# A change to a kernel

A Trainium2 kernel in raw Bass. Each change is traced through the code before it is run; then its result is given, and at the end why.

## The kernel

This version passes the check below. Parts that the changes do not touch are left out, as marked.

~~~python
from contextlib import ExitStack
from itertools import zip_longest
import concourse.bass as bass
from concourse import mybir
from concourse.alu_op_type import AluOpType as ALU
F32 = mybir.dt.float32
BF16 = mybir.dt.bfloat16
I32 = mybir.dt.int32
ACT = mybir.ActivationFunctionType
AX_X = mybir.AxisListType.X
P = 128
DM = 256
T = 256
TC = T // P
FC = DM // P
# ... lines 16 to 21 left out
N_EXP = 64
TOP = 6
CAP = 96
FF = 128
SHARED = 512
BIG = 1e30
LAMBDA_INIT = 0.8 - 0.6
def past(b, n):
    return True if not isinstance(b, int) else b >= n
def opens(a):
    return isinstance(a.n, int) and a.n == 0
def held(eng, count):
    if isinstance(count, int):
        return count
    register = eng.alloc_register()
    eng.reg_mov(register, count)
    return register
# ... lines 39 to 41 left out
        base = (at - lag) % 3
        self.slot = (base + shift) % 3
        self.turn = (self.n - base) // 3 if isinstance(t, int) else None
        self.on = not isinstance(t, int) or 0 <= self.n < n_batches
# ... lines 46 to 48 left out
def run_stage(eng, step, n_batches, lags, shift, begin):
    first = next(f for f in range(lags + 3, lags + 6) if (n_batches - f) % 3 == 0)
    for t in range(begin, first):
        whole(step(lambda lag, t=t: At(t, t, lag, n_batches, shift)))
    with eng.Fori(0, (n_batches - first) // 3) as i:
        for r in range(3):
            def at_lag(lag, r=r):
                a = At(i * 3 + (first + r), first + r, lag, n_batches, shift)
                a.turn = i + (first + r - lag - (first + r - lag) % 3) // 3
                return a
            whole(step(at_lag))
def run_both(eng, self_step, cross_step, n_batches, self_lags, cross_lags):
    shift = n_batches % 3
    run_stage(eng, self_step, n_batches, self_lags, 0, 0)
    for t in range(self_lags):
        ending = self_step(lambda lag, t=n_batches + t: At(t, t, lag, n_batches, 0))
        opening = cross_step(lambda lag, t=t: At(t, t, lag, n_batches, shift))
        for _ in zip_longest(ending, opening):
            pass
# ... lines 68 to 74 stand in the diff
    RM = RK + NP
    SCALE = HD ** -0.5
# ... lines 77 to 79 left out
    N_TOK = n_batches * T
    STACK_LOADS = []
    for is_q in (True, False):
        part_of = [pair[0 if is_q else 1] for pair in PAIRS]
        at = 0
# ... lines 85 to 99 left out
    KEYS = ctxT_in.shape[1]
    E = 2
    D = HD // E
    NGR = 8
# ... lines 104 to 108 left out
    QW, KW = E * T, E * KEYS
# ... lines 110 to 116 stand in the diff
        at = 0
        while at < len(part_of):
            n_run = 1
            while at + n_run < len(part_of) and part_of[at + n_run] == part_of[at] + n_run:
# ... lines 121 to 130 left out
    with ExitStack() as ctx:
        def sb(label, shape, dt=F32):
            return ctx.enter_context(nc.sbuf_tensor(f"att_{label}", shape, dt))
        sems = []
        def sem(label):
            sems.append(nc.alloc_semaphore(f"att_{label}"))
            return sems[-1]
# ... lines 138 to 142 left out
        p_k = ctx.enter_context(nc.psum_tensor("self_p_k", [P, 512], F32))
# ... lines 144 to 150 left out
        o_bias = sb("o_bias", [P, TC, DM])
# ... lines 152 to 158 stand in the diff
        qkb = sb("qkb", [P, 2, 2, T])
# ... lines 160 to 191 left out
        e_bias = sb("cross_e_bias", [P, TC, N_EXP])
        lam_in = sb("cross_lam_in", [P, 4, 8])
        lam_pr = sb("cross_lam_pr", [P, 2, 8])
# ... lines 195 to 206 stand in the diff
        cqk = qk[:, :, :, :].rearrange("p z c n -> p (z c n)")[:, 0:QW + KW]
# ... lines 208 to 224 left out
        x2T = sb("cross_x2T", [P, 3, FC, T])
        gate_e = sb("cross_gate_e", [P, TC, N_EXP])
        gate_1 = sb("cross_gate_1", [P, TC, N_EXP])
        gate = sb("cross_gate", [P, TC, N_EXP])
        gate_b = sb("cross_gate_b", [P, TC, N_EXP + 2])
# ... lines 230 to 251 stand in the diff
        s_pj = sem("projection_in_psum")
# ... lines 253 to 285 left out
        s_y = sem("y_ready")
# ... lines 287 to 293 stand in the diff
        c_x = [sem(f"cross_x_loaded{p}") for p in range(3)]
# ... lines 295 to 318 left out
        c_exp = sem("cross_probs_ready")
# ... lines 320 to 337 left out
        c_lg = sem("cross_logits_in_psum")
# ... lines 339 to 356 stand in the diff
        block = ctx.enter_context(nc.Block())
        @block.sync
        def _(sp):
# ... lines 360 to 374 left out
            def cross_loads():
                loads = [(w_q[:, :, :, :].rearrange("p f c m -> p f (c m)"), CW["q"].rearrange("(f p) m -> p f m", p=P)),
                         (w_k[:, :, :, :].rearrange("p f c m -> p f (c m)"), CW["k"].rearrange("(f p) m -> p f m", p=P)),
                         (cb_proj[:, :], CW["proj_bias"]),
# ... lines 379 to 385 stand in the diff
                for dst, src in loads:
                    sp.dma_start(dst, src).then_inc(c_wts, 16)
                assert len(loads) == C_N_LOADS
            def step(at_lag):
                X, A, B, M, S, O, R = (at_lag(lag) for lag in range(7))
                if X.on:
                    if past(X.n, 3):
                        sp.wait_ge(s_vp, X.n - 2)
                    sp.dma_start(xT[:, X.slot, :, :], xT_rows[X.n]).then_inc(s_x[X.slot], 16)
# ... lines 395 to 400 left out
                if B.on:
# ... lines 402 to 408 left out
                    for is_q, row, src_row, m in STACK_LOADS:
                        stack, src = (q_stack, q_src) if is_q else (k_stack, k_src)
                        sp.dma_start(stack[row:row + m, B.slot, :], src[src_row:src_row + m, :])\
                          .then_inc(s_st[B.slot], 16)
                if R.on:
                    sp.wait_ge(s_yb, R.n + 1)
                    sp.dma_start(res_rows[R.n], y_res[:, R.slot, :, :]).then_inc(s_bst[R.slot], 16)
                    if opens(R):
# ... lines 417 to 424 stand in the diff
                        sp.dma_start(rows[O.n], zeros[:, :, :]).then_inc(s_zero, 16)
# ... lines 426 to 444 left out
            def cross_step(at_lag):
                X, A, B, M, S, R, Q = (at_lag(lag) for lag in (0, 1, 2, 3, 4, 6, 7))
# ... lines 447 to 467 left out
                if B.on:
# ... lines 469 to 475 left out
                    for e in range(E):
                        q_src = cq_dram[B.slot][e].rearrange("t (d h) n -> (t d) (h n)", h=NH)
                        k_src = ck_dram[B.slot][e].rearrange("t (d h) n -> (t d) (h n)", h=NH)
                        for is_q, row, src_row, m in C_STACK_LOADS:
                            stack, src, n = (q_stack, q_src, T) if is_q else (k_stack, k_src, KEYS)
# ... lines 481 to 485 left out
                if R.on:
                    sp.wait_ge(c_r2, R.n + 1)
                    sp.dma_start(yT_out[R.n], x2T[:, R.slot, :, :]).then_inc(c_tst[R.slot], 16)
# ... lines 489 to 493 left out
                                     cnmaxT[k * E * NH:(k + 1) * E * NH, M.slot, :]).then_inc(c_mr[M.slot], 16)
# ... lines 495 to 500 stand in the diff
                    sp.wait_ge(c_wts, 16)
                    sp.wait_ge(c_lo, n_lo)
                    if past(A.n, 3):
                        sp.wait_ge(c_st[A.slot], 16 * C_N_ST * A.turn)
# ... lines 505 to 510 left out
            sp.wait_ge(s_zero, 16 * len(moe) * (n_batches + 1))
# ... lines 512 to 514 left out
            for p in range(3):
# ... lines 516 to 521 stand in the diff
            def scores(S, g):
                if g or past(S.n, 1):
                    pe.wait_ge(s_exp, NG * S.n + g)
                if g == 0:
                    pe.wait_ge(s_mr[S.slot], 16 * NP * (S.turn + 1))
# ... lines 527 to 756 left out
            def cross_step(at_lag):
# ... lines 758 to 764 left out
                if opens(A):
                    pe.wait_ge(c_wts, 16 * C_N_LOADS)
                    pe.wait_ge(c_init, C_N_INIT)
# ... lines 768 to 774 stand in the diff
                        pe.wait_ge(c_v, 2 * (A.n - 1))
# ... lines 776 to 841 left out
                if B.on:
# ... lines 843 to 849 stand in the diff
                    mm.then_inc(c_vp, 1)
# ... lines 851 to 879 left out
                if M.on:
                    n_nmp = held(pe, M.n + 1)
                    pe.wait_ge(c_init, C_N_INIT)
                    pe.wait_ge(c_nmp, n_nmp)
# ... lines 884 to 890 stand in the diff
# ... lines 891 to 913 left out
                if R.on:
# ... lines 915 to 931 stand in the diff
            run_both(pe, step, cross_step, n_batches, LAGS, C_LAGS)
        @block.scalar
        def _(act):
            act.wait_ge(s_wp, 48)
            act.activation(identb[:, :], ident[:, :], ACT.Copy).then_inc(s_init, 1)
            def exp(S, g):
# ... lines 938 to 940 left out
                act.activation(probs[:, g % 4, :], p_sc[:, :, :].rearrange("p b n -> p (b n)"), ACT.Exp,
                               scale=SCALE).then_inc(s_exp, 1)
# ... lines 943 to 1053 left out
            def cross_step(at_lag):
# ... lines 1055 to 1069 left out
                if R.on:
                    act.wait_ge(c_sh, R.n + 1)
                    if past(R.n, 3):
                        act.wait_ge(c_stored[R.slot], 16 * R.turn)
# ... lines 1074 to 1077 left out
                    for c in range(TC):
                        ins = act.activation(y_sb[:, R.slot, c, :], y_sum[:, c, :], ACT.Identity,
                                             bias=shift[:, c:c + 1], scale=crstd[:, c:c + 1])
                    ins.then_inc(c_y, 1)
                if A.on and not shared(A):
                    copy_k(A)
# ... lines 1084 to 1091 stand in the diff
                if R.on:
                    act.wait_ge(c_r2p, R.n + 1)
                    if past(R.n, 3):
                        act.wait_ge(c_lg, R.n - 2)
                        act.wait_ge(c_tst[R.slot], 16 * R.turn)
                    act.activation(x2T[:, R.slot, :, :].rearrange("p f n -> p (f n)"), p_q[:, :], ACT.Copy).then_inc(c_r2, 1)
# ... lines 1098 to 1167 left out
        def _(dve):
# ... lines 1169 to 1290 left out
            def choose(R):
                c = 5 * R.n
                n_biased = held(dve, c + 3)
                dve.wait_ge(c_init, C_N_INIT)
                dve.wait_ge(c_gc, n_biased)
                for tc in range(TC):
                    ins = dve.max(top_v[:, tc, :], gate_b[:, tc, :])
                ins.then_inc(c_gc, 1)
                n_top = held(dve, c + 4)
                dve.wait_ge(c_init, C_N_INIT)
                dve.wait_ge(c_gc, n_top)
                for tc in range(TC):
                    ins = dve.match_replace(without[:, tc, :], top_v[:, tc, :], gate_b[:, tc, :], -BIG)
                ins.then_inc(c_gc, 1)
# ... lines 1305 to 1311 stand in the diff
                dve.wait_ge(c_mask, Q.n + 1)
                dve.tensor_tensor(gate_m[:, :, :], gate[:, :, :], mask[:, :, :], ALU.mult).then_inc(c_gm, 1)
                dve.wait_ge(c_gm, c + 1)
                dve.tensor_reduce(gate_s[:, :], gate_m[:, :, :], AX_X, ALU.add).then_inc(c_gm, 1)
                dve.wait_ge(c_gm, c + 2)
                dve.tensor_scalar(gate_s1[:, :], gate_s[:, :], 1e-20, None, ALU.add).then_inc(c_gm, 1)
# ... lines 1318 to 1320 left out
                if past(Q.n, 3):
                    dve.wait_ge(c_pst[Q.slot], 16 * Q.turn)
                for tc in range(TC):
# ... lines 1324 to 1364 stand in the diff
                if M.on:
# ... lines 1366 to 1374 left out
                if S.on:
# ... lines 1376 to 1392 stand in the diff
                    dve.wait_ge(c_red, NGR * (M.n + 1))
# ... lines 1394 to 1417 left out
                if O.on:
                    dve.wait_ge(c_out, O.n + 1)
                    dve.wait_ge(c_res_in[O.slot], 16 * (O.turn + 1))
# ... lines 1421 to 1424 left out
                    dve.tensor_tensor(y_sum[:, :, :].rearrange("p c n -> p (c n)"), p_q[:, :],
                                      x_res[:, O.slot, :, :].rearrange("p c n -> p (c n)"), ALU.add).then_inc(c_sum, 1)
                yield
                if B.on:
                    cross_reduce(B, 2)
# ... lines 1430 to 1436 stand in the diff
                    for c in range(TC):
                        dve.bn_stats(cstats[:, c, :], y_sum[:, c, :]).then_inc(c_ln, 1)
                    n_stats = held(dve, base + 2)
                    dve.wait_ge(c_init, C_N_INIT)
# ... lines 1441 to 1444 left out
                        dve.bn_aggr(cmv[:, c, :], cstats[:, c, :]).then_inc(c_ln, 1)
# ... lines 1446 to 1452 stand in the diff
            def step(at_lag):
                A, O, R = (at_lag(lag) for lag in (1, 5, 6))
                if opens(O):
                    pool.wait_ge(s_wts, 16 * N_LOADS)
                    pool.wait_ge(s_init, N_INIT)
                if R.on:
                    pool.wait_ge(s_y, R.n + 1)
                    if past(R.n, 3):
                        pool.wait_ge(s_bst[R.slot], 16 * R.turn)
# ... lines 1462 to 1491 left out
                if O.on:
# ... lines 1493 to 1497 left out
                    pool.tensor_scalar(var_eps[:, :], mv[:, :, 1], EPS, None, ALU.add).then_inc(s_ve, 1)
# ... lines 1499 to 1501 left out
                if A.on:
                    pool.wait_ge(s_mid, A.n + 1)
                    pool.tensor_tensor(parts[:, :, 2, :, :].rearrange("p z c n -> p z (c n)"),
# ... lines 1505 to 1569 stand in the diff
                    pool.wait_ge(c_ln, n_mv)
                    if past(O.n, 1):
                        pool.wait_ge(c_y, n_y)
                    pool.tensor_scalar(cvar_eps[:, :], cmv[:, :, 1], EPS, None, ALU.add).then_inc(c_ve, 1)
                    pool.tensor_scalar(neg_mean[:, :], cmv[:, :, 0], -1.0, None, ALU.mult).then_inc(c_ve, 1)
                    n_ve = held(pool, 2 * (O.n + 1))
                    pool.wait_ge(c_init, C_N_INIT)
                    pool.wait_ge(c_ve, n_ve)
# ... lines 1578 to 1599 stand in the diff
    ROW = DM + N_EXP
    SK = SHARED // P
    NF = n_batches // 2
# ... lines 1603 to 1617 stand in the diff
    finish_at = {u: f for f, u in enumerate(FINISH)}
    scale_at = {u + 2: f for f, u in enumerate(FINISH)}
    store_at = {u + 3: f for f, u in enumerate(FINISH)}
    x_rows = x2.rearrange("(b c p) d -> b p c d", p=P, c=TC)
# ... lines 1622 to 1625 left out
    with ExitStack() as ctx:
        def sb(label, shape, dt=F32):
            return ctx.enter_context(nc.sbuf_tensor(f"ffn_{label}", shape, dt))
        def sem(label):
            return outer.enter_context(nc.semaphore(f"ffn_{label}"))
        def bank(label):
            return ctx.enter_context(nc.psum_tensor(f"ffn_{label}", [P, 512], F32))
        ident = sb("ident", [P, P])
# ... lines 1634 to 1639 stand in the diff
        x_sb = sb("x_sb", [P, 3, TC, DM])
        xg = sb("xg", [CAP, NX, EJ, ROW])
# ... lines 1642 to 1648 left out
        both = sb("both_sums", [P, 2, FT, DM])
# ... lines 1650 to 1656 left out
        shift = sb("shift", [P, 3, FT])
# ... lines 1658 to 1665 stand in the diff
        s_g = [sem(f"tokens_gathered{p}") for p in range(NX)]
# ... lines 1667 to 1690 left out
        def _(sp):
            for dst, src in ((ident[:, :], C["ident"]),
# ... lines 1693 to 1700 stand in the diff
                        sp.wait_ge(s_hp, 2 * (t - 2))
                    sp.dma_start(xT[:, t % 3, :, :], x2T[t]).then_inc(s_x[t % 3], 16)
# ... lines 1703 to 1727 left out
        def _(pe):
            pe.wait_ge(s_w, 48)
            for u in range(END):
# ... lines 1731 to 1772 left out
                if u in out_at:
# ... lines 1774 to 1777 left out
                    for j in range(EJ):
# ... lines 1779 to 1784 stand in the diff
                t, second = u // 2, u % 2
                if u in hidden_at:
                    k = hidden_at[u]
# ... lines 1788 to 1809 left out
        def _(dve):
            dve.memset(xg[:, :, :, :], 0.0).then_inc(s_z, 1)
            dve.memset(neg_half[:, :], -0.5).then_inc(s_z, 1)
            for u in range(END):
# ... lines 1814 to 1825 left out
                if not second and 1 <= t <= n_batches:
                    b = t - 1
                    dve.wait_ge(s_yp, b + 1)
                    dve.tensor_tensor(acc[:, b * TC * DM:(b + 1) * TC * DM], p_y[:, :],
                                      x_sb[:, b % 3, :, :].rearrange("p c n -> p (c n)"), ALU.add).then_inc(s_y, 1)
                if u in out_at:
# ... lines 1832 to 1834 left out
                    if k >= 3:
                        for j in range(EJ):
                            dve.wait_ge(s_add[j], 16 * (k - 2))
                    for j in range(EJ):
# ... lines 1839 to 1844 stand in the diff
                    dve.wait_ge(s_y, 2 * (f + 1))
                    if f >= 3:
                        dve.wait_ge(s_o, f - 2)
                    dve.tensor_tensor(r_sb[:, f % 3, :, :].rearrange("p c n -> p (c n)"),
                                      both[:, f % 2, :, :].rearrange("p c n -> p (c n)"),
                                      acc[:, f * FT * DM:(f + 1) * FT * DM], ALU.add).then_inc(s_sum, 1)
# ... lines 1851 to 1853 left out
                    for c in range(FT):
                        ins = dve.bn_stats(stats[:, c, :], r_sb[:, f % 3, c, :])
                    ins.then_inc(s_st, 1)
# ... lines 1857 to 1859 left out
                    for c in range(FT):
                        ins = dve.bn_aggr(mv[:, f % 3, c, :], stats[:, c, :])
                    ins.then_inc(s_mv, 1)
# ... lines 1863 to 1869 stand in the diff
                    out=xg[:, k % NX, j, :], out_offset=None, in_=x2[:, :],
                    in_offset=bass.IndirectOffsetOnAxis(ap=slots[:, e:e + 1], axis=0),
                    bounds_check=n_tok - 1, oob_is_err=False).then_inc(s_g[k % NX], 16)
            def add(k, j):
# ... lines 1874 to 1876 left out
                pool.indirect_dma_start(
                    out=moe[j][:, :], out_offset=bass.IndirectOffsetOnAxis(ap=slots[:, e:e + 1], axis=0),
                    in_=ye[:, k % 3, j, :], in_offset=None, bounds_check=n_tok + CAP - 1, oob_is_err=True,
                    compute_op=ALU.add).then_inc(s_add[j], 16)
            for u in range(END):
                if u in gather_at:
                    k = gather_at[u]
# ... lines 1884 to 1889 stand in the diff
                    k = add_at[u]
                    pool.wait_ge(s_ye, k + 1)
                    add(k, 0)
# ... lines 1893 to 1900 left out
                if u in finish_at:
# ... lines 1902 to 1908 left out
                    pool.tensor_scalar(neg_mean[:, :], mv[:, f % 3, :, 0], -1.0, None, ALU.mult).then_inc(s_ve, 1)
# ... lines 1910 to 1914 left out
def program(nc, A, out):
    x = A["x"]
    n_tok = x.shape[0]
    n_batches = n_tok // T
    W = {k: {n[len(k) + 1:]: a for n, a in A.items() if n.startswith(k + "_")} for k in ("self", "cross", "ffn", "const")}
    x1 = nc.dram_tensor("x1", [n_tok, DM], F32, kind="Internal").ap()
# ... lines 1921 to 1932 stand in the diff
    out = {"x": a["x"].reshape(-1, DM)}
    out["x_by_feature"] = a["x"].transpose(0, 2, 1).reshape(-1, T)
    out["ctx_by_feature"] = a["ctx_1024"].transpose(0, 2, 1).reshape(-1, a["ctx_1024"].shape[1])
# ... lines 1936 to 1955 left out
    freqs = np.power(f32(10000.0), np.arange(0, HD, 2, dtype=f32) / f32(HD)).astype(f32)
    angles = (np.arange(T, dtype=f32)[:, None] * freqs[None]).astype(f32).astype(np.float64)
    out["const_cos"] = np.repeat(np.cos(angles).astype(f32).T, NH, 0)
# ... lines 1959 to 1965 stand in the diff
# ... lines 1966 to 1969 left out
    A = {n[3:]: nc.dram_tensor(n, v.shape, mybir.dt.from_np(v.dtype), kind="ExternalInput").ap()
         for n, v in arrays.items()}
    n_tok = A["x"].shape[0]
# ... lines 1973 to 1976 left out
~~~

## The check

Each version is built for the chip and then run in the instruction-level simulator with its race detector on. The run must end, and the outputs must be finite and agree with the reference within bounds. A version can fail by a data race, a semaphore race, a deadlock, NaN or inf, wrong values, a read of memory that it has not written, or a refusal by the build. The simulator fills memory that was never written with NaN and refuses most reads of bytes that still belong to an earlier tile.

## Change 1, to the kernel above

~~~diff
--- before.py
+++ after.py
@@ -68,7 +68,7 @@
     run_stage(eng, cross_step, n_batches, cross_lags, shift, self_lags)
     for t in range(n_batches, n_batches + cross_lags):
         whole(cross_step(lambda lag, t=t: At(t, t, lag, n_batches, shift)))
-def attention(nc, n_batches, x_in, xT_in, W, ctxT_in, CW, consts, y_out, res_out, z_out, yT_out, table, moe):
+def attention(nc, n_batches, x_in, xT_in, W, ctxT_in, CW, consts, y_out, res_out, z_out, yT_out, counts_out, moe):
     LAGS = 6
     NR = 2
     RK = 6 * HD
@@ -110,7 +110,7 @@
     C_SCALE = D ** -0.5
     EARLY = 3
     C_N_LOADS = 12 + TC
-    C_N_INIT = 9
+    C_N_INIT = 5
     C_STACK_LOADS = []
     for is_q in (True, False):
         part_of = [pair[0 if is_q else 1] for pair in PAIRS]
@@ -152,7 +152,6 @@
         next_bias = sb("next_bias", [P, TC, DM])
         neg_half = sb("neg_half", [P, TC])
         zeros = sb("zeros", [P, TC, DM])
-        spare = sb("spare_rows", [CAP, N_EXP], I32)
         cos_t = sb("cos_t", [P, T])
         sin_t = sb("sin_t", [P, T])
         xT = sb("xT", [P, 3, FC, T])
@@ -195,12 +194,9 @@
         lam_e = sb("cross_lam_e", [P, 2])
         lam_n = sb("cross_lam_n", [P, 1])
         lam_1 = sb("cross_lam_1", [P, 1])
-        earlier_f = sb("cross_earlier_f", [P, P])
-        earlier = sb("cross_earlier", [P, P], BF16)
-        everyone = sb("cross_everyone", [P, P], BF16)
+        until_f = sb("cross_until_f", [P, P])
+        until = sb("cross_until", [P, P], BF16)
         ones = sb("cross_ones", [P, P], BF16)
-        e_number_f = sb("cross_e_number_f", [1, N_EXP])
-        e_number = sb("cross_e_number", [P, N_EXP], BF16)
         cx_sb = xT
         cxT = sb("cross_xT", [P, FC, T])
         ctxT = sb("cross_ctxT", [P, 3, FC, KEYS])
@@ -230,22 +226,16 @@
         top_v = sb("cross_top_v", [P, TC, 8])
         without = sb("cross_without", [P, TC, N_EXP + 2])
         mask = sb("cross_mask", [P, TC, N_EXP], BF16)
-        mask_sum = sb("cross_mask_sum", [P, N_EXP], BF16)
-        key = sb("cross_key", [P, TC, N_EXP])
-        key_8 = sb("cross_key_8", [P, TC, 8])
-        slot_i = sb("cross_slot_i", [P, 3, TC, TOP], I32)
+        counts = sb("cross_counts", [N_EXP, 3, T], BF16)
         gate_m = sb("cross_gate_m", [P, TC, N_EXP])
         gate_s = sb("cross_gate_s", [P, TC])
         gate_s1 = sb("cross_gate_s1", [P, TC])
         gate_r = sb("cross_gate_r", [P, TC])
         prob = sb("cross_prob", [P, 3, TC, N_EXP])
-        tok_f = sb("cross_tok_f", [P, TC])
-        tok_i = sb("cross_tok_i", [P, 3, TC], I32)
         s_wp = sem("projection_weights_loaded")
         s_cs = sem("angles_loaded")
         s_wts = sem("other_weights_loaded")
-        s_sp = sem("spare_rows_ready")
-        s_zero = sem("sums_and_table_cleared")
+        s_zero = sem("sums_cleared")
         s_init = sem("init_done")
         s_x = [sem(f"x_loaded{p}") for p in range(3)]
         s_res_in = [sem(f"residual_loaded{p}") for p in range(3)]
@@ -287,7 +277,6 @@
         s_yb = sem("y_biased")
         s_stored = [sem(f"y_stored{p}") for p in range(3)]
         s_bst = [sem(f"biased_y_stored{p}") for p in range(3)]
-        s_table = sem("table_cleared")
         c_wts = sem("cross_weights_loaded")
         c_init = sem("cross_init_done")
         c_lam = sem("cross_lambda_chain")
@@ -339,18 +328,13 @@
         c_ge = sem("cross_gate_exp_ready")
         c_gc = sem("cross_gate_chain")
         c_mask = sem("cross_mask_ready")
-        c_pos = sem("cross_positions_in_psum")
-        c_key = sem("cross_positions_read")
-        c_k8 = sem("cross_slots_sorted")
+        c_pos = sem("cross_counts_in_psum")
+        c_cnt = sem("cross_counts_ready")
         c_gm = sem("cross_gate_sum_chain")
-        c_msum = sem("cross_mask_summed")
         c_prob = sem("cross_prob_ready")
-        c_slot = sem("cross_slots_ready")
-        c_tok = sem("cross_tokens_ready")
-        c_tk = sem("cross_token_chain")
         c_tst = [sem(f"cross_x2T_stored{p}") for p in range(3)]
         c_pst = [sem(f"cross_prob_stored{p}") for p in range(3)]
-        c_scat = [sem(f"cross_slots_scattered{p}") for p in range(3)]
+        c_cst = [sem(f"cross_counts_stored{p}") for p in range(3)]
         c_ones = sem("cross_k_rows_of_ones")
         def shared(A):
             return isinstance(A.n, int) and A.n < 4
@@ -379,7 +363,7 @@
                          (cw_v[:, :, :], CW["v"].rearrange("(f p) m -> p f m", p=P)),
                          (cw_o[:, :, :], CW["o"].rearrange("(k p) m -> p k m", p=P)),
                          (w_r[:, :, :], CW["r"].rearrange("(f p) e -> p f e", p=P)),
-                         (earlier_f[:, :], consts["earlier"])]
+                         (until_f[:, :], consts["until"])]
                 loads += [(lam_in[:, n, :], CW["lam"][n:n + 1, :].to_broadcast([P, 8])) for n in range(4)]
                 loads += [(e_bias[:, c, :], CW["e_bias"].to_broadcast([P, N_EXP])) for c in range(TC)]
                 loads += [(cv_bias[:, :], CW["v_bias"])]
@@ -417,8 +401,6 @@
                         cross_loads()
                 if O.on:
                     if opens(O):
-                        sp.wait_ge(s_sp, 1)
-                        sp.dma_start(table.rearrange("(c e) o -> c (e o)", e=N_EXP), spare[:, :]).then_inc(s_table, 16)
                         for m in moe:
                             sp.dma_start(m[N_TOK:N_TOK + CAP, :], zeros[0:CAP, 0, :]).then_inc(s_zero, 16)
                     for rows in moe_rows:
@@ -495,6 +477,8 @@
                 if Q.on:
                     sp.wait_ge(c_prob, Q.n + 1)
                     sp.dma_start(cy_rows[Q.n][:, :, DM:DM + N_EXP], prob[:, Q.slot, :, :]).then_inc(c_pst[Q.slot], 16)
+                    sp.wait_ge(c_cnt, Q.n + 1)
+                    sp.dma_start(counts_out[Q.n], counts[:, Q.slot, :]).then_inc(c_cst[Q.slot], 16)
                 yield
                 if A.on:
                     n_lo = held(sp, A.n + 1)
@@ -516,6 +500,7 @@
                 sp.wait_ge(c_stored[p], 16 * len(range((p - n_batches) % 3, n_batches, 3)))
                 sp.wait_ge(c_pst[p], 16 * len(range((p - n_batches) % 3, n_batches, 3)))
                 sp.wait_ge(c_tst[p], 16 * len(range((p - n_batches) % 3, n_batches, 3)))
+                sp.wait_ge(c_cst[p], 16 * len(range((p - n_batches) % 3, n_batches, 3)))
         @block.tensor
         def _(pe):
             pe.wait_ge(s_wp, 48)
@@ -768,7 +753,7 @@
                 if A.on:
                     pe.wait_ge(c_x[A.slot], 16 * (A.turn + 1))
                     if R.on and past(R.n, 1):
-                        pe.wait_ge(c_key, R.n)
+                        pe.wait_ge(c_cnt, R.n)
                     if past(A.n, 3):
                         pe.wait_ge(c_mT, A.n - 2)
                     elif past(A.n, 2):
@@ -843,7 +828,7 @@
                     if A.on:
                         pe.wait_ge(c_qe, 2 * (A.n + 1))
                     elif R.on:
-                        pe.wait_ge(c_key, R.n)
+                        pe.wait_ge(c_cnt, R.n)
                     for f in range(FC):
                         mm = pe.matmul(p_k[0:KEYS, 0:DM], ctxT[:, B.slot, f, :], cw_v[:, f, :],
                                        start=(f == 0), stop=(f == FC - 1))
@@ -884,7 +869,7 @@
                     if B.on:
                         pe.wait_ge(c_v, 2 * (B.n + 1))
                     elif R.on and past(R.n, 1):
-                        pe.wait_ge(c_key, R.n)
+                        pe.wait_ge(c_cnt, R.n)
                     for c in range(TC):
                         mm = pe.transpose(p_k[0:NP * E * NH, c * P // 2:(c + 1) * P // 2].bitcast(BF16),
                                           cnmax_parts[:, c, :, :].rearrange("p t u -> p (t u)"), identb[:, :])
@@ -915,17 +900,11 @@
                     if M.on:
                         pe.wait_ge(c_mT, M.n + 1)
                     elif past(R.n, 1):
-                        pe.wait_ge(c_key, R.n)
+                        pe.wait_ge(c_cnt, R.n)
                     pe.wait_ge(c_mask, R.n + 1)
-                    if past(R.n, 1):
-                        pe.wait_ge(c_msum, 2 * R.n)
-                    for tc in range(TC):
-                        out = p_k[:, tc * N_EXP:(tc + 1) * N_EXP]
-                        pe.matmul(out, earlier[:, :], mask[:, tc, :], start=True, stop=False)
-                        if tc == 1:
-                            pe.matmul(out, everyone[:, :], mask[:, 0, :], start=False, stop=False)
-                        pe.matmul(out, everyone[:, :], mask_sum[:, :], start=False, stop=False)
-                        mm = pe.matmul(out, ones[:, :], e_number[:, :], start=False, stop=True)
+                    pe.matmul(p_k[0:N_EXP, 0:P], mask[:, 0, :], until[:, :], start=True, stop=True)
+                    pe.matmul(p_k[0:N_EXP, P:T], mask[:, 0, :], ones[:, :], start=True, stop=False)
+                    mm = pe.matmul(p_k[0:N_EXP, P:T], mask[:, 1, :], until[:, :], start=False, stop=True)
                     mm.then_inc(c_pos, 1)
                 if S.on:
                     cross_values(S, 7)
@@ -1084,8 +1063,8 @@
                 yield
                 if opens(X):
                     act.wait_ge(c_wts, 16 * C_N_LOADS)
-                    act.activation(earlier[:, :], earlier_f[:, :], ACT.Copy, scale=float(N_EXP)).then_inc(c_init, 1)
-                    act.wait_ge(c_lam, 3)
+                    act.activation(until[:, :], until_f[:, :], ACT.Copy).then_inc(c_init, 1)
+                    act.wait_ge(c_lam, 2)
                     act.activation(lam_e[:, :], lam_e[:, :], ACT.Exp).then_inc(c_lam, 1)
                 if S.on:
                     cross_exp(S, 2)
@@ -1305,7 +1284,6 @@
                 dve.wait_ge(c_gc, c + 5)
                 if past(R.n, 1):
                     dve.wait_ge(c_pos, R.n)
-                    dve.wait_ge(c_msum, 2 * R.n)
                 dve.tensor_scalar(mask[:, :, :], without[:, :, 0:N_EXP], -BIG, None, ALU.is_equal).then_inc(c_mask, 1)
             def weights(Q):
                 c = 4 * Q.n
@@ -1324,41 +1302,25 @@
                     ins = dve.tensor_scalar(prob[:, Q.slot, tc, :], gate_m[:, tc, :], gate_r[:, tc:tc + 1], None,
                                             ALU.mult)
                 ins.then_inc(c_prob, 1)
-            def positions(R):
+            def copy_counts(R):
                 dve.wait_ge(c_pos, R.n + 1)
-                dve.tensor_tensor(key[:, :, :], p_k[:, 0:TC * N_EXP].rearrange("p (c e) -> p c e", c=TC),
-                                  mask[:, :, :], ALU.mult).then_inc(c_key, 1)
-            def sort_slots(Q):
-                n_key = held(dve, Q.n + 1)
-                dve.wait_ge(c_init, C_N_INIT)
-                dve.wait_ge(c_key, n_key)
-                for tc in range(TC):
-                    ins = dve.max(key_8[:, tc, :], key[:, tc, :])
-                ins.then_inc(c_k8, 1)
-                dve.wait_ge(c_k8, Q.n + 1)
-                if past(Q.n, 3):
-                    dve.wait_ge(c_scat[Q.slot], 16 * TC * TOP * Q.turn)
-                dve.tensor_scalar(slot_i[:, Q.slot, :, :], key_8[:, :, 0:TOP], 1.0, None, ALU.subtract)\
-                   .then_inc(c_slot, 1)
+                if past(R.n, 3):
+                    dve.wait_ge(c_cst[R.slot], 16 * R.turn)
+                dve.tensor_copy(counts[:, R.slot, :], p_k[0:N_EXP, 0:T]).then_inc(c_cnt, 1)
             def cross_step(at_lag):
                 X, B, M, S, O, R, Q = (at_lag(lag) for lag in (0, 2, 3, 4, 5, 6, 7))
                 if opens(X):
-                    dve.memset(everyone[:, :], float(N_EXP)).then_inc(c_init, 1)
                     dve.memset(ones[:, :], 1.0).then_inc(c_init, 1)
-                    dve.memset(mask_sum[:, :], 0.0).then_inc(c_init, 1)
                     dve.memset(gate_b[:, :, N_EXP:N_EXP + 2], BIG).then_inc(c_init, 1)
-                    dve.memset(e_number[:, :], 0.0).then_inc(c_lam, 1)
                     dve.wait_ge(c_wts, 16 * C_N_LOADS)
                     dve.tensor_tensor(lam_pr[:, :, :], lam_in[:, 0:4:2, :], lam_in[:, 1:4:2, :], ALU.mult).then_inc(c_lam, 1)
-                    dve.wait_ge(c_lam, 2)
+                    dve.wait_ge(c_lam, 1)
                     dve.tensor_reduce(lam_e[:, :], lam_pr[:, :, :], AX_X, ALU.add).then_inc(c_lam, 1)
                 if B.on and not past(B.n, 3):
                     dve.wait_ge(s_sc, NG * (n_batches - 2 + B.n))
                     dve.memset(k_stack[P // 4:P // 2, B.slot, 0:NH * KEYS + KPAD], 1.0).then_inc(c_ones, 1)
                 if M.on:
                     cross_reduce(M, EARLY)
-                if Q.on:
-                    sort_slots(Q)
                 if O.on:
                     cross_normalise(O, 3)
                 yield
@@ -1376,17 +1338,15 @@
                     cross_normalise(S, 0)
                 yield
                 if opens(X):
+                    dve.wait_ge(c_lam, 3)
+                    dve.tensor_tensor(lam_n[:, :], lam_e[:, 1:2], lam_e[:, 0:1], ALU.subtract).then_inc(c_lam, 1)
                     dve.wait_ge(c_lam, 4)
-                    dve.tensor_tensor(lam_n[:, :], lam_e[:, 1:2], lam_e[:, 0:1], ALU.subtract).then_inc(c_lam, 1)
+                    dve.tensor_scalar(lam_n[:, :], lam_n[:, :], LAMBDA_INIT, None, ALU.subtract).then_inc(c_lam, 1)
                     dve.wait_ge(c_lam, 5)
-                    dve.tensor_scalar(lam_n[:, :], lam_n[:, :], LAMBDA_INIT, None, ALU.subtract).then_inc(c_lam, 1)
+                    dve.tensor_scalar(lam_1[:, :], lam_n[:, :], 1.0, None, ALU.add).then_inc(c_lam, 1)
                     dve.wait_ge(c_lam, 6)
-                    dve.tensor_scalar(lam_1[:, :], lam_n[:, :], 1.0, None, ALU.add).then_inc(c_lam, 1)
-                    dve.wait_ge(c_lam, 7)
                     dve.tensor_scalar(cv_bias[:, :], cv_bias[:, :], lam_1[:, 0:1], None, ALU.mult).then_inc(c_init, 1)
                     dve.tensor_scalar(cw_o[:, :, :], cw_o[:, :, :], 1.0 - LAMBDA_INIT, None, ALU.mult).then_inc(c_init, 1)
-                    dve.wait_ge(c_tk, 1)
-                    dve.tensor_copy(e_number[0:1, :], e_number_f[0:1, :]).then_inc(c_init, 1)
                 if M.on:
                     cross_reduce(M, EARLY + 4)
                     chain = 3 * M.n
@@ -1430,7 +1390,7 @@
                 if S.on:
                     cross_normalise(S, 2)
                 if R.on:
-                    positions(R)
+                    copy_counts(R)
                 if O.on:
                     dve.wait_ge(c_sum, O.n + 1)
                     base = 4 * O.n
@@ -1446,7 +1406,6 @@
             run_both(dve, step, cross_step, n_batches, LAGS, C_LAGS)
         @block.gpsimd
         def _(pool):
-            pool.iota(spare[:, :], pattern=[[0, N_EXP]], base=N_TOK, channel_multiplier=1).then_inc(s_sp, 1)
             pool.wait_ge(s_cs, 32)
             cos2 = cos_t[:, :].unsqueeze(1).to_broadcast([P, 2, T])
             sin2 = sin_t[:, :].unsqueeze(1).to_broadcast([P, 2, T])
@@ -1505,65 +1464,17 @@
                                        qk_rest[:, :, :, :].rearrange("p z c n -> p z (c n)"),
                                        parts[:, :, 1, :, :].rearrange("p z c n -> p z (c n)"), ALU.subtract)\
                         .then_inc(s_lo, 1)
-            def scatter(Q, at):
-                for x in at:
-                    tc, k = x // TOP, x % TOP
-                    pool.indirect_dma_start(
-                        out=table[:, :], out_offset=bass.IndirectOffsetOnAxis(
-                            ap=slot_i[:, Q.slot, tc, k:k + 1], axis=0),
-                        in_=tok_i[:, Q.slot, tc:tc + 1], in_offset=None, bounds_check=N_EXP * CAP - 1,
-                        oob_is_err=False).then_inc(c_scat[Q.slot], 16)
-            def scatter_in_round(Q, S, g, at):
-                if S.on:
-                    n_exp = held(pool, NGR * S.n + g + 1)
-                    pool.wait_ge(c_init, C_N_INIT)
-                    pool.wait_ge(c_exp, n_exp)
-                scatter(Q, at)
             def cross_step(at_lag):
-                X, A, S, O, R, Q = (at_lag(lag) for lag in (0, 1, 4, 5, 6, 7))
-                if opens(X):
-                    pool.iota(e_number_f[:, :], pattern=[[1, N_EXP]], base=1, channel_multiplier=0,
-                              allow_small_or_imprecise_dtypes=True).then_inc(c_tk, 1)
-                    pool.iota(tok_f[:, :], pattern=[[P, TC]], base=-T, channel_multiplier=1,
-                              allow_small_or_imprecise_dtypes=True).then_inc(c_init, 1)
-                if opens(Q):
-                    pool.wait_ge(s_table, 16)
-                    pool.wait_ge(c_init, C_N_INIT)
-                if Q.on:
-                    pool.tensor_scalar(tok_f[:, :], tok_f[:, :], float(T), None, ALU.add).then_inc(c_tk, 1)
-                    n_tk, n_scat = held(pool, Q.n + 2), held(pool, 16 * TC * TOP * Q.turn)
-                    n_now = held(pool, Q.n + 1)
-                    pool.wait_ge(c_init, C_N_INIT)
-                    pool.wait_ge(c_tk, n_tk)
-                    if past(Q.n, 3):
-                        pool.wait_ge(c_scat[Q.slot], n_scat)
-                    pool.tensor_copy(tok_i[:, Q.slot, :], tok_f[:, :]).then_inc(c_tok, 1)
-                    if S.on:
-                        n_exp = held(pool, NGR * S.n + 1)
-                    pool.wait_ge(c_init, C_N_INIT)
-                    pool.wait_ge(c_tok, n_now)
-                    pool.wait_ge(c_slot, n_now)
-                    if S.on:
-                        pool.wait_ge(c_exp, n_exp)
-                    scatter(Q, range(0, 1))
-                    scatter_in_round(Q, S, 1, range(1, 3))
-                yield
+                A, O = (at_lag(lag) for lag in (1, 5))
                 if A.on:
                     pool.wait_ge(c_hi, A.n + 1)
                     if past(A.n, 1):
                         pool.wait_ge(c_lo, A.n)
                     pool.tensor_tensor(cqk_rest[:, :], cqk[:, :], cparts[:, 0, :], ALU.subtract).then_inc(c_rest, 1)
-                if Q.on:
-                    scatter_in_round(Q, S, 2, range(3, 4))
-                    scatter_in_round(Q, S, 3, range(4, 6))
-                    scatter_in_round(Q, S, 4, range(6, 7))
                 yield
                 if A.on:
                     pool.wait_ge(c_mid, A.n + 1)
                     pool.tensor_tensor(cparts[:, 2, :], cqk_rest[:, :], cparts[:, 1, :], ALU.subtract).then_inc(c_lo, 1)
-                if Q.on:
-                    scatter_in_round(Q, S, 5, range(7, 9))
-                    scatter_in_round(Q, S, 6, range(9, 10))
                 if O.on:
                     n_mv, n_y = held(pool, 4 * (O.n + 1)), held(pool, O.n)
                     pool.wait_ge(c_init, C_N_INIT)
@@ -1578,22 +1489,11 @@
                     pool.tensor_tensor(crstd[:, :], cvar_eps[:, :], neg_half[:, :], ALU.pow).then_inc(c_rs, 1)
                     pool.wait_ge(c_rs, O.n + 1)
                     pool.tensor_tensor(shift[:, :], neg_mean[:, :], crstd[:, :], ALU.mult).then_inc(c_sh, 1)
-                if R.on:
-                    pool.wait_ge(c_mask, R.n + 1)
-                    pool.wait_ge(c_pos, R.n + 1)
-                    for tc in range(TC):
-                        if tc:
-                            pool.wait_ge(c_msum, 2 * R.n + tc)
-                        pool.tensor_tensor(mask_sum[:, :], mask_sum[:, :], mask[:, tc, :], ALU.add).then_inc(c_msum, 1)
-                if Q.on:
-                    scatter_in_round(Q, S, 7, range(10, 12))
             run_both(pool, step, cross_step, n_batches, LAGS, C_LAGS)
-            for p in range(3):
-                pool.wait_ge(c_scat[p], 16 * TC * TOP * len(range((p - n_batches) % 3, n_batches, 3)))
     nc.all_engine_barrier()
     nc.clear_and_free_semaphores(sems)
     nc.all_engine_barrier()
-def feed_forward(nc, outer, n_batches, W, C, x2, x2T, table, moe, out):
+def feed_forward(nc, outer, n_batches, W, C, x2, x2T, counts, moe, out):
     n_tok = n_batches * T
     EJ = 2
     N_PAIRS = N_EXP // EJ
@@ -1603,15 +1503,21 @@
     FT = 2 * TC
     NX = 6
     NW = 4
-    GATHER = [k * 9 // 8 for k in range(N_PAIRS)]
+    GROUPS = P // n_batches
+    OF_GROUP = N_EXP // GROUPS
+    N_COUNTS = GROUPS + 2
+    PREFIX, META = 1, 3
+    GATHER = [k * 9 // 8 + 4 for k in range(N_PAIRS)]
+    SLOTS = [max(META, k + 1) for k in range(N_PAIRS)]
     LAST_Y = 2 * n_batches
-    FINISH = [LAST_Y + 1 - (NF - 1 - f) * 4 // 3 for f in range(NF)]
+    FINISH = [LAST_Y + 1 - (NF - 1 - f) * 5 // 4 for f in range(NF)]
     END = LAST_Y + 6
     gather_at = {u: k for k, u in enumerate(GATHER)}
-    turn_at = {u + 4: k for k, u in enumerate(GATHER)}
-    hidden_at = {u + 5: k for k, u in enumerate(GATHER)}
-    out_at = {u + 6: k for k, u in enumerate(GATHER)}
-    add_at = {u + 7: k for k, u in enumerate(GATHER)}
+    slots_at = {u: [k for k in range(N_PAIRS) if SLOTS[k] == u] for u in set(SLOTS)}
+    turn_at = {u + 3: k for k, u in enumerate(GATHER)}
+    hidden_at = {u + 4: k for k, u in enumerate(GATHER)}
+    out_at = {u + 5: k for k, u in enumerate(GATHER)}
+    add_at = {u + 6: k for k, u in enumerate(GATHER)}
     weights_at = {u + 1: k for k, u in enumerate(GATHER)}
     rows_at = {u - 3: f for f, u in enumerate(FINISH)}
     both_at = {u - 1: f for f, u in enumerate(FINISH)}
@@ -1634,6 +1540,21 @@
         sw1 = sb("sw1", [P, FC, SHARED])
         sw2 = sb("sw2", [P, SK, DM])
         slots = sb("slots", [CAP, N_EXP], I32)
+        steps = sb("steps", [P, CAP + 4])
+        blocks = sb("blocks", [P, P])
+        count = sb("counts", [P, OF_GROUP, T], BF16)
+        own_n = sb("own_counts", [P, OF_GROUP])
+        first = sb("first_slots", [P, OF_GROUP])
+        beyond = sb("slots_beyond", [P, OF_GROUP])
+        from_first = sb("from_first", [P, OF_GROUP, CAP], BF16)
+        from_beyond = sb("from_beyond", [P, OF_GROUP, CAP], BF16)
+        in_batch = sb("in_batch", [P, OF_GROUP, CAP], BF16)
+        facts = sb("batch_facts", [P, OF_GROUP, 3], BF16)
+        left = sb("slots_left", [CAP, N_EXP])
+        none = sb("no_token", [CAP, N_EXP])
+        base = sb("first_tokens", [CAP, N_EXP])
+        at_most = sb("at_most", [CAP, T], BF16)
+        slots_f = sb("slots_f", [CAP, N_EXP])
         acc = sb("x_plus_shared", [P, n_batches * TC * DM])
         w1 = sb("w1", [P, NW, EJ, FC, FF])
         w2 = sb("w2", [P, NW, EJ, DM])
@@ -1658,8 +1579,16 @@
         neg_half = sb("neg_half", [P, FT])
         p_xg, p_he, p_y, p_ye = (bank(f"p{n}") for n in range(4))
         p_h = ctx.enter_context(nc.psum_tensor("ffn_ph", [P, 2, 512], F32))
+        p_cnt = ctx.enter_context(nc.psum_tensor("ffn_pcnt", [P, 2, 512], F32))
         s_w = sem("weights_loaded")
-        s_tb = sem("table_loaded")
+        s_cl = sem("counts_loaded")
+        s_cc = sem("first_slot_chain")
+        s_pre = sem("first_slots_in_psum")
+        s_meta = sem("batches_of_slots_in_psum")
+        s_bc = sem("first_token_chain")
+        s_cp = sem("counts_of_slots_in_psum")
+        s_sf = sem("slots_counted")
+        s_sl = sem("slots_ready")
         s_z = sem("rows_cleared")
         s_x = [sem(f"x_loaded{p}") for p in range(3)]
         s_we = [sem(f"expert_weights_loaded{p}") for p in range(NW)]
@@ -1693,8 +1622,13 @@
                              (sw1[:, :, :], W["sw1"].rearrange("(f p) m -> p f m", p=P)),
                              (sw2[:, :, :], W["sw2"].rearrange("(k p) m -> p k m", p=P))):
                 sp.dma_start(dst, src).then_inc(s_w, 16)
-            sp.dma_start(slots[:, :], table.rearrange("(c e) o -> c (e o)", e=N_EXP)).then_inc(s_tb, 16)
             for u in range(-4, END):
+                if u == -3:
+                    sp.dma_start(steps[:, :], C["steps"]).then_inc(s_cl, 16)
+                    sp.dma_start(blocks[:, :], C["blocks"]).then_inc(s_cl, 16)
+                    for g in range(GROUPS):
+                        sp.dma_start(count[g * n_batches:(g + 1) * n_batches, :, :],
+                                     counts[:, g * OF_GROUP:(g + 1) * OF_GROUP, :]).then_inc(s_cl, 16)
                 if u % 2 == 0 and 0 <= u // 2 + 2 < n_batches:
                     t = u // 2 + 2
                     if t >= 3:
@@ -1779,6 +1713,26 @@
                         mm = pe.matmul(p_ye[0:CAP, j * DM:(j + 1) * DM], heT[:, k % 2, j, :], w2[:, k % NW, j, :],
                                        start=True, stop=True)
                     mm.then_inc(s_yep, 1)
+                if u == PREFIX:
+                    pe.wait_ge(s_cl, 16 * N_COUNTS)
+                    pe.wait_ge(s_cc, 1)
+                    pe.matmul(p_ye[:, 0:OF_GROUP], blocks[:, :], own_n[:, :], start=True, stop=True).then_inc(s_pre, 1)
+                if u == META:
+                    pe.wait_ge(s_cc, 9)
+                    for e in range(N_EXP):
+                        g, j = e // OF_GROUP * n_batches, e % OF_GROUP
+                        mm = pe.matmul(p_ye[0:CAP, 64 + 3 * e:67 + 3 * e], in_batch[g:g + n_batches, j, :],
+                                       facts[g:g + n_batches, j, :], start=True, stop=True)
+                    mm.then_inc(s_meta, 1)
+                for k in slots_at.get(u, ()):
+                    if k >= 2:
+                        pe.wait_ge(s_sf, k - 1)
+                    for j in range(EJ):
+                        e = k * EJ + j
+                        g, x = e // OF_GROUP * n_batches, e % OF_GROUP
+                        mm = pe.matmul(p_cnt[0:CAP, k % 2, j * T:(j + 1) * T], in_batch[g:g + n_batches, x, :],
+                                       count[g:g + n_batches, x, :], start=True, stop=True)
+                    mm.then_inc(s_cp, 1)
         @block.scalar
         def _(act):
             for u in range(END):
@@ -1839,6 +1793,45 @@
                         ins = dve.tensor_scalar(ye[:, k % 3, j, :], p_ye[0:CAP, j * DM:(j + 1) * DM],
                                                 wcol[:, k % NX, j:j + 1], None, ALU.mult)
                     ins.then_inc(s_ye, 1)
+                if u == PREFIX:
+                    dve.wait_ge(s_cl, 16 * N_COUNTS)
+                    dve.tensor_copy(own_n[:, :], count[:, :, T - 1]).then_inc(s_cc, 1)
+                    dve.memset(facts[:, :, 2], 1.0).then_inc(s_cc, 1)
+                    dve.tensor_copy(facts[:, :, 1], steps[:, CAP:CAP + 1].to_broadcast([P, OF_GROUP])).then_inc(s_cc, 1)
+                    dve.wait_ge(s_pre, 1)
+                    dve.tensor_copy(first[:, :], p_ye[:, 0:OF_GROUP]).then_inc(s_cc, 1)
+                    dve.wait_ge(s_cc, 4)
+                    dve.tensor_tensor(beyond[:, :], first[:, :], own_n[:, :], ALU.add).then_inc(s_cc, 1)
+                    dve.tensor_copy(facts[:, :, 0], first[:, :]).then_inc(s_cc, 1)
+                    number = steps[:, 0:CAP].unsqueeze(1).to_broadcast([P, OF_GROUP, CAP])
+                    dve.tensor_tensor(from_first[:, :, :], number, first[:, :].unsqueeze(2).to_broadcast(
+                        [P, OF_GROUP, CAP]), ALU.is_ge).then_inc(s_cc, 1)
+                    dve.wait_ge(s_cc, 5)
+                    dve.tensor_tensor(from_beyond[:, :, :], number, beyond[:, :].unsqueeze(2).to_broadcast(
+                        [P, OF_GROUP, CAP]), ALU.is_ge).then_inc(s_cc, 1)
+                    dve.wait_ge(s_cc, 8)
+                    dve.tensor_tensor(in_batch[:, :, :], from_first[:, :, :], from_beyond[:, :, :], ALU.subtract)\
+                       .then_inc(s_cc, 1)
+                if u == META:
+                    fact = p_ye[0:CAP, 64:64 + 3 * N_EXP].rearrange("p (e m) -> p e m", m=3)
+                    dve.wait_ge(s_meta, 1)
+                    dve.tensor_scalar(left[:, :], fact[:, :, 0], -1.0, steps[0:CAP, CAP + 1:CAP + 2], ALU.mult, ALU.add)\
+                       .then_inc(s_bc, 1)
+                    dve.tensor_scalar(none[:, :], fact[:, :, 2], steps[0:CAP, CAP + 3:CAP + 4],
+                                      steps[0:CAP, CAP + 2:CAP + 3], ALU.mult, ALU.add).then_inc(s_bc, 1)
+                    dve.wait_ge(s_bc, 2)
+                    dve.tensor_tensor(base[:, :], none[:, :], fact[:, :, 1], ALU.add).then_inc(s_bc, 1)
+                    dve.wait_ge(s_bc, 3)
+                for k in slots_at.get(u, ()):
+                    dve.wait_ge(s_cp, k + 1)
+                    for j in range(EJ):
+                        e = k * EJ + j
+                        ins = dve.tensor_scalar(at_most[:, :], p_cnt[0:CAP, k % 2, j * T:(j + 1) * T],
+                                                left[:, e:e + 1], base[:, e:e + 1], ALU.is_le, ALU.add,
+                                                accum_out=slots_f[:, e:e + 1])
+                    ins.then_inc(s_sf, 1)
+                    dve.wait_ge(s_sf, k + 1)
+                    dve.tensor_copy(slots[:, k * EJ:(k + 1) * EJ], slots_f[:, k * EJ:(k + 1) * EJ]).then_inc(s_sl, 1)
                 if u in finish_at:
                     f = finish_at[u]
                     dve.wait_ge(s_both, f + 1)
@@ -1863,7 +1856,6 @@
         @block.gpsimd
         def _(pool):
             pool.wait_ge(s_z, 2)
-            pool.wait_ge(s_tb, 16)
             def gather(k, j):
                 e = k * EJ + j
                 pool.indirect_dma_start(
@@ -1884,6 +1876,7 @@
                     if k >= NX:
                         pool.wait_ge(s_gp, k - NX + 1)
                         pool.wait_ge(s_wc, k - NX + 1)
+                    pool.wait_ge(s_sl, k + 1)
                     gather(k, 0)
                     gather(k, 1)
                 if u in add_at:
@@ -1921,12 +1914,12 @@
     x1_res = nc.dram_tensor("x1_with_bias", [n_tok, DM], F32, kind="Internal").ap()
     x2 = nc.dram_tensor("x2_and_gates", [n_tok, DM + N_EXP], F32, kind="Internal").ap()
     x2T = nc.dram_tensor("x2_by_feature", [n_batches, P, FC, T], F32, kind="Internal").ap()
-    table = nc.dram_tensor("slot_table", [N_EXP * CAP, 1], I32, kind="Internal").ap()
+    counts = nc.dram_tensor("token_counts", [n_batches, N_EXP, T], BF16, kind="Internal").ap()
     moe = [nc.dram_tensor(f"expert_sums{j}", [n_tok + CAP, DM], F32, kind="Internal").ap() for j in range(2)]
     with ExitStack() as outer:
         attention(nc, n_batches, x, A["x_by_feature"], W["self"], A["ctx_by_feature"], W["cross"], W["const"],
-                  x1, x1_res, x2, x2T, table, moe)
-        feed_forward(nc, outer, n_batches, W["ffn"], W["const"], x2, x2T, table, moe, out)
+                  x1, x1_res, x2, x2T, counts, moe)
+        feed_forward(nc, outer, n_batches, W["ffn"], W["const"], x2, x2T, counts, moe, out)
 def laid_out(inputs):
     import numpy as np
     a = {n: np.asarray(v) for n, v in inputs.items()}
@@ -1959,7 +1952,12 @@
     out["const_sin"] = np.repeat(np.sin(angles).astype(f32).T, NH, 0)
     out["const_ident"] = np.eye(P, dtype=f32)
     at = np.arange(P)
-    out["const_earlier"] = (at[:, None] < at[None]).astype(f32)
+    out["const_until"] = (at[:, None] <= at[None]).astype(f32)
+    nb = a["x"].shape[0]
+    out["const_blocks"] = ((at[:, None] // nb == at[None] // nb) & (at[:, None] < at[None])).astype(f32)
+    n_tok = out["x"].shape[0]
+    out["const_steps"] = np.concatenate([np.broadcast_to(np.arange(CAP, dtype=f32), (P, CAP)),
+                                         np.stack([T * (at % nb), at, n_tok - T + at, T - n_tok - at], 1)], 1).astype(f32)
     return {n: np.ascontiguousarray(v) for n, v in out.items()}
 def kernel(**inputs):
     import numpy as np
~~~

### Trace

1. The diff, hunk by hunk.
- `attention` takes `counts_out`; `C_N_INIT` goes from 9 to 5; `spare`, `earlier`, `everyone`, `e_number`, `mask_sum`, `key`, `slot_i`, `tok_*` are removed; `until` and `counts` [64, 3, 256] bf16 are added.
- `c_key` becomes `c_cnt`; `c_cst[3]` is new; `s_sp`, `s_table`, `c_msum`, `c_tk`, `c_scat` are removed.
- SP stores `counts[:, Q.slot, :]`; final wait on `c_cst`.
- PE: three matmuls into `p_k[0:64, 0:256]`.
- ACT, DVE: `c_lam` thresholds drop by 1; `copy_counts` replaces `positions`. POOL loses its scatters.
- `feed_forward`: `GROUPS`, `PREFIX`, `META`, `SLOTS`, shifted schedule, new `FINISH`, new SBUF tensors, `p_cnt` (2 banks), new semaphores; SP loads `steps`, `blocks`, `count`; PE and DVE compute `slots`; POOL waits on `s_sl`.
- Host: `const_until`, `const_blocks`, `const_steps`.

2. Counters. `c_init` increments: `until` (ACT), `ones`, `gate_b`, `cv_bias`, `cw_o` make 5. Removed were `everyone`, `mask_sum`, `e_number`, `tok_f`: 9 - 4 = 5, in agreement. `c_lam`: `lam_pr` 1, reduce 2, ACT waits 2 and gives 3, DVE waits 3, 4, 5, 6. The chain is consistent.

3. n_batches. The reference is not printed. The passing `GATHER[31]` = 34, `add_at` = 41, must precede `END` = 2n + 6, so n ≥ 18. `GROUPS = P // n` needs n to divide 128, and 6·n·256/64 tokens per expert at n = 32 would be 768 against `CAP` 96; the kernel evidently keeps the first 96 slots. With n = 32: `GROUPS` 4, `OF_GROUP` 16, `N_COUNTS` 6. Matmul start partitions g = 0, 32, 64, 96 with 32 rows, which the Trainium skill page "TensorE: Matmul & The Clock Gate" lists as tile positions. `acc` at n = 32 is 64 KiB. The steps below take n = 32.

4. Attention counts. `matmul(p_k[0:64,0:128], mask[:,0,:], until)` gives inclusive counts for chunk 0. The second start clears bits only; columns 0:128 keep their data and are not accumulated again. The third adds onto columns 128:256, set by the second. Counts are at most 256, exact in bf16. `mask` is overwritten after `c_pos ≥ R.n`. `weights(Q)` reads `mask` on DVE as before. `counts` slot reuse waits on `c_cst ≥ 16·R.turn`; SP stores after `c_cnt ≥ Q.n+1`, with Q one step behind R, so no cycle arises. The barrier after the final `c_cst` wait orders the DRAM reads in `feed_forward`.

5. PSUM space: 4 banks + `p_h` 2 + `p_cnt` 2 = 8, exactly full. New SBUF: `count` 8 KiB, three [16, 96] bf16 at 3 KiB, about 2.5 KiB more; the total cannot be formed.

6. Loads. `s_cl` gets 2 + 4 DMAs; both waits are for the full 96. Exact.

7. `s_cc` chain. DVE increments in order: `own_n` 1, memset 2, `facts[...,1]` 3, `first` 4, `beyond` 5, `facts[...,0]` 6, `from_first` 7, `from_beyond` 8, `in_batch` 9. The DVE queue is strict FIFO. PE's prefix matmul waits for 1; `p_ye` is otherwise written at `META`, u = 3, and at `out_at` from u = 4 + 5 = 9. `blocks` and `own_n` are both fp32. `beyond` reads `own_n` and `first` behind wait 4. `from_beyond` waits 5, `in_batch` waits 8. PE at `META` waits 9, which also covers the read of `p_ye[:, 0:16]`.

8. The `META` matmuls: which PE tiles write `p_ye`? Outputs are `p_ye[0:96, 64+3e:67+3e]`, columns 64 to 255, all in the single bank `p_ye`. Operands start at partition g: e = 0..15 at 0, e = 16..31 at 32, e = 32..47 at 64, e = 48..63 at 96, each K = 32. These are four row tiles. Between e = 15 and e = 16 there is no wait; only the last matmul carries an increment. The Trainium skill page "PSUM — Partial Sum Buffer" states that different row tiles may not access one bank at once, that software must synchronise them, and that such writes into one bank and quadrant gave error 1004 or silently wrong sums. All write quadrants 0 to 2. Matmuls of distinct row groups run concurrently, so in-order start does not separate e = 15 from e = 16. This is an unordered bank conflict at three boundaries, present on every schedule.

9. The slot matmuls. k = 0, 1, 2 fall at u = 3 (`max(3, k+1)`). Both j of a pair share a group, since 16 is even, so each pair uses one row tile in bank `k % 2`. Reuse waits `s_sf ≥ k-1`, the read of pair k-2. At k = 8 (row tile 32, bank 0) the earlier write k = 6 is covered by `s_sf ≥ 7`. k = 0 on row tile 0 follows e = 63 on row tile 96 but in another bank. Clean.

10. DVE slot loop. `left`, `none`, `base` are chained by `s_bc` 2 and 3. Each `tensor_scalar` writes `at_most[:, :]`, j = 0 and j = 1 back to back, with no wait between: a same-engine write after write onto the same bytes. `at_most` is never read, but nothing orders the two writes beyond queue order; the passing code waits between dependent same-engine operations. This is a second candidate for the race detector. Across k, `wait_ge(s_sf, k+1)` orders it. `slots_f` is read after that wait. POOL gathers after `s_sl ≥ k+1`; `SLOTS[k]` = k+1 precedes `GATHER[k]` ≥ k+4.

11. `p_ye` at u = 9. PE writes `p_ye[0:96, 0:512]` for k = 0, over columns that DVE read at `META`. The gather waits on `s_sl ≥ 1`, which follows `s_bc ≥ 3`; the chain gather, turn, hidden, out carries this transitively; those wait lines are left out.

12. Values. Slot c lies in batch b with first ≤ c < beyond; token = 256·b + count of t with inclusive count ≤ c − first. `facts[...,1]` = 256·b ≤ 7936 is exact in bf16; `first` matters only below 96. An empty slot: `none` = n_tok − 256 + c, counts 0 ≤ c give 256, total n_tok + c, the spare row. A filled slot: `none` = 0. This holds only if `accum_out` sums with `base` applied once; the Trainium skill does not say whether the second scalar seeds the sum.

13. Schedule. `add_at` last = 34 + 4 + 6 = 44. `FINISH[0]` = 65 − 75//4 = 47, `both_at` 46 > 44; previously 65 − 20 = 45, `both_at` 44 > 41. Steps of 5/4 keep entries distinct. The waits for `both` are left out.

14. Weighing. Counters, slot arithmetic and schedule close. The first fault met is the `META` loop: row tiles 0, 32, 64, 96 writing bank `p_ye` with no wait, on every schedule. Next comes the unordered double write of `at_most`, also a data race if flagged. The meaning of `accum_out` leaves some room for wrong values or a refusal by the build. The forecast is a data race through the PSUM bank conflict.

Verdict before the run: it fails with a data race (chance of passing: 30 in 100).

### Result

The version failed with a data race.

~~~text
PsumBankConflict: PSUM bank conflict (core 0): PE WRITE(ffn_p3) and the earlier PE WRITE(ffn_p3) both use PSUM bank 3, partitions 0-31, and nothing orders them: the earlier instruction is PE instruction #9801 and engine PE is only synchronized with PE instructions through #9769. PSUM collision: two Tensor Engine matmuls from different row tiles (stationary operands at SBUF partitions 0 and 32, tiling mode 32x128) write the same PSUM bank quadrant (partitions 0-95 and 0-95) without ordering. The PE array runs different row tiles of one tiling mode concurrently; on trn2 this is NRT error 1004 (PSUM_COLLISION) at 4 or more fp32 columns per matmul and silently wrong sums at 1-2 columns.
Prior Instruction I-13584 :  PE Matmult out=[dt.float32@ffn_p3_set+109:[[512, 96], [1, 3]]] in=[dt.bfloat16@ffn_batch_facts_set+45:[[48, 32], [1, 3]], dt.bfloat16@ffn_in_batch_set+1440:[[1536, 32], [1, 96]]] start_tensor_calc=True stop_tensor_calc=True tile_size=(32, 128) tile_position=(0, 0) 
Current Instruction I-13585 :  PE Matmult out=[dt.float32@ffn_p3_set+112:[[512, 96], [1, 3]]] in=[dt.bfloat16@ffn_batch_facts_set+1536:[[48, 32], [1, 3]], dt.bfloat16@ffn_in_batch_set+49152:[[1536, 32], [1, 96]]] start_tensor_calc=True stop_tensor_calc=True tile_size=(32, 128) tile_position=(32, 0) 
~~~

## Trying a fix

Step 8 found this fault. Offsets 109 and 112 of `ffn_p3` are `64 + 3 * e` for e = 15 and 16, at tile positions (0, 0) and (32, 0). A repair can order all three group boundaries; counting each group's last matmul on `s_meta` and waiting for it does so.

~~~diff
--- before.py
+++ after.py
@@ -1721,8 +1721,11 @@
                     pe.wait_ge(s_cc, 9)
                     for e in range(N_EXP):
+                        if e and e % OF_GROUP == 0:
+                            pe.wait_ge(s_meta, e // OF_GROUP)
                         g, j = e // OF_GROUP * n_batches, e % OF_GROUP
                         mm = pe.matmul(p_ye[0:CAP, 64 + 3 * e:67 + 3 * e], in_batch[g:g + n_batches, j, :],
                                        facts[g:g + n_batches, j, :], start=True, stop=True)
-                    mm.then_inc(s_meta, 1)
+                        if j == OF_GROUP - 1:
+                            mm.then_inc(s_meta, 1)
                 for k in slots_at.get(u, ()):
                     if k >= 2:
@@ -1815,5 +1818,5 @@
                 if u == META:
                     fact = p_ye[0:CAP, 64:64 + 3 * N_EXP].rearrange("p (e m) -> p e m", m=3)
-                    dve.wait_ge(s_meta, 1)
+                    dve.wait_ge(s_meta, GROUPS)
                     dve.tensor_scalar(left[:, :], fact[:, :, 0], -1.0, steps[0:CAP, CAP + 1:CAP + 2], ALU.mult, ALU.add)\
                        .then_inc(s_bc, 1)
~~~

PE waits for 1, 2 and 3 on `s_meta` before e = 16, 32 and 48, each supplied by its own earlier matmul, so no cycle arises. DVE waits for all 4 before reading `fact`. The slot matmuls change row tile only behind `s_sf`, which covers the bank's last reader. No space is added. What remains open is what the first fault may hide: the back-to-back writes of `at_most`, and the meaning of `accum_out` with `base`. Chance of passing: 70 in 100.

The patched version failed with a data race.

~~~text
RaceCondition: Single-core race (core 0)
WRITE(ffn_at_most) without proper synchronization with prior op WRITE(ffn_at_most) which is DVE instruction #2433, but this WRITE is only synchronized with DVE instructions through #2432.
Prior Instruction I-15316 : DVE TensorScalarPtr wait:S[ffn_counts_of_slots_in_psum]>=1 out=[dt.bfloat16@ffn_at_most_set:[[256, 96], [1, 256]], dt.float32@ffn_slots_f_set:[[64, 96], [1, 1]]] in=[dt.float32@ffn_pcnt_set:[[1024, 96], [1, 256]], dt.float32@ffn_slots_left_set:[[64, 96], [1, 1]], dt.float32@ffn_first_tokens_set:[[64, 96], [1, 1]]] op0=AluOpType.is_le reverse0=False op1=AluOpType.add reverse1=False apply_transpose=False is_tensor_scalar_addr=False is_scalar_tensor_tensor=False is_tensor_tensor_scan=False negate_second_output=False 
[cut]
~~~

### A second try, on top of the first

The `PsumBankConflict` is gone; step 10's second candidate, which it hid, now shows. The rest of the message is cut. Both writes are of `ffn_at_most`; the prior is DVE instruction #2433, which waited for `ffn_counts_of_slots_in_psum` >= 1, so it belongs to k = 0. In the loop over `EJ` = 2, j = 0 and j = 1 both write all of `at_most[:, :]`, and `ins.then_inc(s_sf, 1)` follows only j = 1. No wait covers #2433; the later write knows DVE only through #2432. This recurs in every pair, while `wait_ge(s_sf, k + 1)` orders successive pairs. A repair can order j = 1 after j = 0. A second buffer would also serve but take space, so each j now counts on `s_sf`. The two thresholds on it become multiples of `EJ`. The `slots_f` columns are distinct.

~~~diff
--- before.py
+++ after.py
@@ -1730,5 +1730,5 @@
                 for k in slots_at.get(u, ()):
                     if k >= 2:
-                        pe.wait_ge(s_sf, k - 1)
+                        pe.wait_ge(s_sf, EJ * (k - 1))
                     for j in range(EJ):
                         e = k * EJ + j
@@ -1830,9 +1830,11 @@
                     for j in range(EJ):
                         e = k * EJ + j
+                        if j:
+                            dve.wait_ge(s_sf, EJ * k + j)
                         ins = dve.tensor_scalar(at_most[:, :], p_cnt[0:CAP, k % 2, j * T:(j + 1) * T],
                                                 left[:, e:e + 1], base[:, e:e + 1], ALU.is_le, ALU.add,
                                                 accum_out=slots_f[:, e:e + 1])
-                    ins.then_inc(s_sf, 1)
-                    dve.wait_ge(s_sf, k + 1)
+                        ins.then_inc(s_sf, 1)
+                    dve.wait_ge(s_sf, EJ * (k + 1))
                     dve.tensor_copy(slots[:, k * EJ:(k + 1) * EJ], slots_f[:, k * EJ:(k + 1) * EJ]).then_inc(s_sl, 1)
                 if u in finish_at:
~~~

At pair k, DVE waits for `2 * k + 1` before j = 1 and for `2 * k + 2` before the copy into `slots`; its own earlier increments supply both, so it cannot stall. PE waits for `2 * (k - 1)`, which is pairs 0 to k - 2 read in full, as before. No other printed line uses `s_sf`, and no space is added. The remaining risks are the sum that `accum_out` gives with `base`, and faults in the later gather and add schedule. Chance of passing: 77 in 100.

The patched version passed the check.

The run confirms both repairs together in the simulator; the patched version was not run on a chip. Each fault is cured by a completion wait. Nothing printed reads `at_most`, so the last patch orders two writes of discarded bytes and changes no output value. The first forecast's "change row tile only behind `s_sf`" is false: k = 0 moves from row tile 96 to 0 with no such wait, safely, in another bank.

## Why change 1 failed

The Trainium skill page "PSUM — Partial Sum Buffer" and the first message give the deciding rule: row tiles of one tiling mode run concurrently and may not write one bank and quadrant together, even on disjoint columns. Before the change this loop did not exist, and the printed matmuls into `p_ye` took `heT` on one row tile.

The second rule is the race detector's: a DVE write over bytes that an earlier DVE instruction wrote needs a wait that covers the earlier one or an explicit drain, even when nobody reads the bytes. `at_most` was new with the change.

A chip is likely harmed by the first fault: the page forbids the access and reports error 1004 from 4 columns and wrong sums at 1-2; these writes have 3, a width neither source covers.

The trace in hindsight. Step 8 decided the first run, naming the boundary between e = 15 and e = 16 that the message reports; step 10 decided the second, with the double write of `at_most` that the first fault had hidden. One detail is false: step 10 writes `SLOTS[k]` = k+1, but `max(META, k + 1)` gives 3 for k = 0 and 1, as step 9 has it; the order before `GATHER[k]` still holds, since `GATHER[0]` is 4 and `GATHER[1]` is 5.

Step 3 guessed n_batches = 32; tile position (32, 0) at e = 16 confirms it. Steps 11 and 13 rested on left-out waits; the patched version keeps that schedule and passes in the simulator. Step 12's doubt about `accum_out` is settled for the simulator only, since the same operands gave right values.

To carry over. When successive matmuls take their operands from partition slices whose start changes (0, 32, 64, 96), check at each change of start whether the outputs share a PSUM bank and quadrant. If they do, and the matmuls are in one tiling mode, a completion wait or an explicit drain must stand between the row tiles, whatever columns they write. Check as well each DVE output that is written only to be discarded: two DVE writes of it need a wait or an explicit drain between them too, for the race detector to pass them.
